# A change to a kernel

A Trainium2 kernel in Tile for eight cores. Each change is traced through the code before it is run; then its result is given, and at the end why.

## The inputs

From the reference program:

~~~python
kernel_name = 'mk_conv_preact_d2_conv_nhwc768_r4_8c146f'
_drawn_inputs = setup_float32
def setup_float32(seed: int=0):
    np.random.seed(seed)
    _w = jnp.asarray
    def _rec_inputs():
        import jax
        import jax.numpy as jnp
        _gk = jax.random.key(0)
        x = -0.0001538 + 1 * jax.random.normal(jax.random.fold_in(_gk, 1), (8, 32, 32, 192), jnp.float32)
        return x
    x = _rec_inputs()
    def _L0_conv_setup():
        import jax, jax.numpy as jnp
        import numpy as np
        DIM = 192
        NUM_HEADS = 12
        key = jax.random.key(0)
        k1, k2, k3 = jax.random.split(key, 3)
        x = jax.random.normal(k1, (8, 32, 32, DIM), dtype=jnp.float32)
        lim_qkv = float(np.sqrt(6.0 / (DIM + 3 * DIM)))
        lim_o = float(np.sqrt(6.0 / (DIM + DIM)))
        w_qkv = jax.random.uniform(k2, (DIM, 3 * DIM), jnp.float32, -lim_qkv, lim_qkv)
        w_o = jax.random.uniform(k3, (DIM, DIM), jnp.float32, -lim_o, lim_o)
        return {'x': x, 'w_qkv': w_qkv, 'w_o': w_o}
    _L0_conv_all = _L0_conv_setup()
    _L0_conv_in = {k: v for k, v in _L0_conv_all.items() if k in ('w_qkv', 'w_o')}
    del _L0_conv_all
    def _L1_conv_setup():
        import jax, jax.numpy as jnp
        import numpy as np
        DIM = 192
        NUM_BLOCKS = 4
        BLOCK = DIM // NUM_BLOCKS
        SCALE = 0.02
        def _block_mul(t, w):
            return jnp.einsum('...bd,bdk->...bk', t, w)
        key = jax.random.key(0)
        ks = jax.random.split(key, 7)
        x = jax.random.normal(ks[0], (8, 16, 16, DIM), dtype=jnp.float32)
        w1 = SCALE * jax.random.normal(ks[1], (2, NUM_BLOCKS, BLOCK, BLOCK), dtype=jnp.float32)
        b1 = SCALE * jax.random.normal(ks[2], (2, NUM_BLOCKS, BLOCK), dtype=jnp.float32)
        w2 = SCALE * jax.random.normal(ks[3], (2, NUM_BLOCKS, BLOCK, BLOCK), dtype=jnp.float32)
        b2 = SCALE * jax.random.normal(ks[4], (2, NUM_BLOCKS, BLOCK), dtype=jnp.float32)
        lim = 1.0 / np.sqrt(DIM)
        bias_w = jax.random.uniform(ks[5], (DIM, DIM), minval=-lim, maxval=lim, dtype=jnp.float32)
        bias_b = jax.random.uniform(ks[6], (DIM,), minval=-lim, maxval=lim, dtype=jnp.float32)
        return {'x': x, 'w1': w1, 'b1': b1, 'w2': w2, 'b2': b2, 'bias_w': bias_w, 'bias_b': bias_b}
    _L1_conv_all = _L1_conv_setup()
    _L1_conv_in = {k: v for k, v in _L1_conv_all.items() if k in ('w1', 'b1', 'w2', 'b2', 'bias_w', 'bias_b')}
    del _L1_conv_all
    return {'x': x, 'L0_conv_w_qkv': _L0_conv_in['w_qkv'], 'L0_conv_w_o': _L0_conv_in['w_o'], 'L1_conv_w1': _L1_conv_in['w1'], 'L1_conv_b1': _L1_conv_in['b1'], 'L1_conv_w2': _L1_conv_in['w2'], 'L1_conv_b2': _L1_conv_in['b2'], 'L1_conv_bias_w': _L1_conv_in['bias_w'], 'L1_conv_bias_b': _L1_conv_in['bias_b']}
def setup_float32(seed=0):
    import zlib
    import numpy as np
    out = dict(_drawn_inputs(seed))
    spreads = {}
    factors = {'L1_conv_w1': 3.392, 'L1_conv_b1': 8.0, 'L1_conv_w2': 2.739}
    for name, (base, spread) in spreads.items():
        noise = np.random.default_rng([zlib.crc32(name.encode()), seed]).standard_normal(out[name].shape)
        drawn = base * np.exp(spread * noise) if base else spread * noise
        out[name] = jnp.asarray(drawn.astype(out[name].dtype))
    for name, factor in factors.items():
        out[name] = (out[name] * factor).astype(out[name].dtype)
    return out
def setup_inputs():
    return {k: jnp.asarray(v).astype(jnp.bfloat16) for k, v in setup_float32(0).items()}
~~~

## The kernel

This version passes the check below.

~~~python
from collections import deque
import contextlib
import ml_dtypes
import numpy as np
import concourse.bass as bass
import concourse.tile as tile
from concourse import mybir
from concourse.libnrt import PhysicalAddress, get_dma_mask_from_physical, logical_to_physical_core_id
BF = mybir.dt.bfloat16
F32 = mybir.dt.float32
U32 = mybir.dt.uint32
ACT = mybir.ActivationFunctionType
ALU = mybir.AluOpType
RG = [list(range(8))]
PIECES = [(0, 2), (2, 3), (3, 4)]
def input_shard_spec():
    return {"x": (("core_a", "core_b", "hbm"), None, None, None)}
def _consts():
    p = np.arange(128)[:, None]
    a = np.arange(4)[None, :]
    tok = p * 4 + a
    h, w = tok // 32, tok % 32
    ke = np.arange(272)
    kh = np.concatenate([2 * (ke // 17), 2 * (ke // 17) + 1])
    kw = np.concatenate([ke % 17, ke % 17])
    th = 2 * np.pi * ((h[:, :, None] * kh + w[:, :, None] * kw) % 32) / 32.0
    fwd = np.concatenate([np.cos(th), -np.sin(th)], axis=2) / 32.0
    c = np.where((kw == 0) | (kw == 16), 1.0, 2.0) / 32.0
    thi = th.transpose(2, 1, 0).reshape(544, 512)
    ire = c[:, None] * np.cos(thi)
    iim = -c[:, None] * np.sin(thi)
    inv = np.zeros((128, 9, 512))
    for par in range(2):
        o = 272 * par
        for j in range(2):
            inv[:, 4 * par + j] = ire[o + j * 128:o + (j + 1) * 128]
            inv[:, 4 * par + 2 + j] = iim[o + j * 128:o + (j + 1) * 128]
        inv[64 * par:64 * par + 16, 8] = ire[o + 256:o + 272]
        inv[64 * par + 32:64 * par + 48, 8] = iim[o + 256:o + 272]
    bf = ml_dtypes.bfloat16
    ident = np.eye(128).astype(bf)
    g = np.kron(np.eye(16), np.ones((6, 6)) / 6144.0).astype(np.float32)
    return fwd.astype(bf), inv.astype(bf), ident, g
def kernel(tc, ins, outs):
    nc = tc.nc
    x = ins["x"]
    out = outs[0]
    fwd_np, inv_np, id_np, g_np = _consts()
    fwd_d = nc.inline_tensor(fwd_np, name="c_fwd")
    inv_d = nc.inline_tensor(inv_np, name="c_inv")
    id_d = nc.inline_tensor(id_np, name="c_id")
    g_d = nc.inline_tensor(g_np, name="c_g")
    V, S, P, T = nc.vector, nc.scalar, nc.gpsimd, nc.tensor
    W, NCH = 256, 4
    with contextlib.ExitStack() as es:
        es.enter_context(tc.manual_schedule(engines={mybir.EngineType.PE}))
        cst = es.enter_context(tc.sbuf_pool(name="cst", bufs=1))
        ppool = es.enter_context(tc.sbuf_pool(name="pp", bufs=8))
        wk = es.enter_context(tc.sbuf_pool(name="wk", bufs=2))
        xs = cst.tile([128, 8, 192], BF, name="xs")
        xsv = xs[:].rearrange("p (a s) c -> p s a c", s=2)
        xv = x[:, :, :, :].flatten().rearrange("(s p a c) -> s p a c", s=2, p=128, a=4)
        nc.sync.dma_start(out=xsv[:, 0], in_=xv[0])
        nc.scalar.dma_start(out=xsv[:, 1], in_=xv[1])
        ident = cst.tile([128, 128], BF, name="ident")
        nc.sync.dma_start(out=ident[:], in_=id_d[:, :])
        wqkv = cst.tile([96, 2, 576], BF, name="wqkv")
        nc.scalar.dma_start(out=wqkv[:], in_=ins["L0_conv_w_qkv"][:, :].rearrange("(a p) n -> p a n", p=96))
        gm = cst.tile([96, 96], F32, name="gm")
        nc.sync.dma_start(out=gm[:], in_=g_d[:, :])
        wo = cst.tile([96, 2, 192], BF, name="wo")
        nc.sync.dma_start(out=wo[:], in_=ins["L0_conv_w_o"][:, :].rearrange("(a p) n -> p a n", p=96))
        bw = cst.tile([96, 2, 192], BF, name="bw")
        nc.sync.dma_start(out=bw[:], in_=ins["L1_conv_bias_w"][:, :].rearrange("(a p) n -> p a n", p=96))
        w1bd = cst.tile([96, 2, 3, 96], BF, name="w1bd")
        w2bd = cst.tile([96, 2, 2, 96], BF, name="w2bd")
        wqp = cst.tile([96, 2, 12, 32], BF, name="wqp")
        wkp = cst.tile([96, 2, 12, 32], BF, name="wkp")
        V.memset(wkp[:].bitcast(U32), 0)
        V.memset(wqp[:].bitcast(U32), 0)
        ones = cst.tile([128, 1], BF, name="ones")
        V.memset(ones[:], 1.0)
        warm = cst.tile([128, 512], BF, name="warm")
        P.memset(warm[:].bitcast(U32), 0)
        P.memset(w1bd[:].bitcast(U32), 0)
        P.memset(w2bd[:].bitcast(U32), 0)
        for hf in range(2):
            for b in range(2):
                sl = slice(48 * b, 48 * b + 48)
                nc.sync.dma_start(out=w1bd[sl, hf, 0:2, sl], in_=ins["L1_conv_w1"][:, 2 * hf + b, :, :].rearrange("r d k -> d r k"))
                nc.sync.dma_start(out=w2bd[sl, hf, :, sl], in_=ins["L1_conv_w2"][:, 2 * hf + b, :, :].rearrange("r d k -> d r k"))
        b1 = cst.tile([96, 2, 2], BF, name="b1")
        b2c = cst.tile([96, 2, 2], BF, name="b2c")
        for hf in range(2):
            nc.sync.dma_start(out=b1[:, :, hf:hf + 1], in_=ins["L1_conv_b1"][:, 2 * hf:2 * hf + 2, :].rearrange("r b k -> (b k) r").unsqueeze(2))
            nc.sync.dma_start(out=b2c[:, :, hf:hf + 1], in_=ins["L1_conv_b2"][:, 2 * hf:2 * hf + 2, :].rearrange("r b k -> (b k) r").unsqueeze(2))
        brow = cst.tile([97, 2, 2, 96], BF, name="brow")
        nc.sync.dma_start(out=brow[96:97, :, :, :], in_=ins["L1_conv_b2"][:, :, :].rearrange("r (h b) k -> h r (b k)", h=2).unsqueeze(0))
        bbrow = cst.tile([97, 192], BF, name="bbrow")
        nc.sync.dma_start(out=bbrow[96:97, :], in_=ins["L1_conv_bias_b"][:].unsqueeze(0))
        fwd = cst.tile([128, 4, 1088], BF, name="fwd")
        inv = cst.tile([128, 9, 512], BF, name="inv")
        for t in range(0, 4, 2):
            nc.sync.dma_start(out=fwd[:, t:t + 2, :], in_=fwd_d[:, t:t + 2, :])
        nc.sync.dma_start(out=inv[:], in_=inv_d[:, :, :])
        for hf in range(2):
            P.tensor_copy(wkp[:, hf, :, 0:16], wqkv[:, hf, 192:384].rearrange("p (h d) -> p h d", h=12))
        for hf in range(2):
            P.tensor_copy(wqp[:, hf, :, 0:16], wqkv[:, hf, 0:192].rearrange("p (h d) -> p h d", h=12))
        vaug = cst.tile([128, 8, 12, 17], BF, name="vaug")
        V.memset(vaug[:, :, :, 16:17], 1.0)
        mhalf = cst.tile([96, 2], F32, name="mhalf")
        P.memset(mhalf[:], -0.5)
        xT = cst.tile([96, 2, 1024], BF, name="xT")
        xn = cst.tile([96, 2, 1024], BF, name="xn")
        qT = cst.tile([128, 3, 1024], BF, name="qT")
        kT = cst.tile([128, 3, 1024], BF, name="kT")
        x1 = cst.tile([128, 8, 192], BF, name="x1")
        x1T = cst.tile([97, 2, 1024], BF, name="x1T")
        P.memset(x1T[96:97, :, :].bitcast(U32), 0x3F803F80)
        r1 = cst.tile([97, 2, 560], BF, name="r1")
        i1 = cst.tile([96, 2, 560], BF, name="i1")
        P.memset(r1[0:96, :, 544:560], 0.0)
        P.memset(r1[96:97, :, :].bitcast(U32), 0x3F803F80)
        P.memset(i1[:, :, 544:560], 0.0)
        sums = cst.tile([96, 2, 2, NCH], F32, name="sums")
        def rstd_from(gs, name):
            var = wk.tile([96, 2, 1], F32, name=f"var{name}", bufs=1)
            V.tensor_tensor(var[:], gs[:, :, 0:1], gs[:, :, 0:1], ALU.mult)
            V.tensor_tensor(var[:], gs[:, :, 1:2], var[:], ALU.subtract)
            V.tensor_scalar(var[:], var[:], 0.0, 1e-5, ALU.max, ALU.add)
            rs = wk.tile([96, 2], F32, name=f"rs{name}", bufs=1)
            P.tensor_tensor(rs[:], var[:].rearrange("p a b -> p (a b)"), mhalf[:], ALU.pow)
            return rs
        def qk_proj(dst, wp, g, c0, c1, ps, eng):
            n = c1 - c0
            for hf in range(2):
                T.matmul(ps[:, 0:n], wp[:, hf, 4 * g:4 * g + 4, :].rearrange("p h d -> p (h d)"), xn[:, hf, c0:c1], start=hf == 0, stop=hf == 1)
            if eng == 0:
                V.tensor_copy(dst[:, g, c0:c1], ps[:, 0:n])
            else:
                S.copy(dst[:, g, c0:c1], ps[:, 0:n])
        with tc.psum_pool(name="ps0", bufs=1) as ps0:
            wm = ps0.tile([128, 512], F32, name="wm")
            for _ in range(7):
                T.matmul(wm[:], warm[:, 0:128], warm[:], start=True, stop=True)
            xTp = [ps0.tile([96, 1024], BF, name=f"xTp{hf}") for hf in range(2)]
            xsq = wk.tile([128, 8, 192], BF, name="xsq", bufs=1)
            sv = xsq[:].rearrange("p (a s) c -> p s a c", s=2)
            V.tensor_tensor(sv[:, 0], xsv[:, 0], xsv[:, 0], ALU.mult)
            V.tensor_tensor(sv[:, 1], xsv[:, 1], xsv[:, 1], ALU.mult)
            stp = ps0.tile([96, 2, 2], F32, name="stp")
            us = [0, 2, 4, 6, 1, 3, 5, 7]
            for i, u in enumerate(us):
                for hf in range(2):
                    T.transpose(xTp[hf][:, u * 128:(u + 1) * 128], xs[:, u, hf * 96:(hf + 1) * 96], ident[:])
            for i, u in enumerate(us):
                for hf in range(2):
                    cs = slice(hf * 96, (hf + 1) * 96)
                    T.matmul(stp[:, hf, 0:1], xs[:, u, cs], ones[:], start=i == 0 and hf == 0, stop=False, skip_group_check=True)
                    T.matmul(stp[:, hf, 1:2], xsq[:, u, cs], ones[:], start=False, stop=i == 7 and hf == 1, skip_group_check=True)
            st1 = wk.tile([96, 2, 2], F32, name="st1", bufs=1)
            V.tensor_copy(st1[:], stp[:])
            gp = ps0.tile([96, 2, 2], F32, name="gp")
            T.matmul(gp[:].rearrange("p a b -> p (a b)"), gm[:], st1[:].rearrange("p a b -> p (a b)"), start=True, stop=True)
            gs1 = wk.tile([96, 2, 2], F32, name="gs1", bufs=1)
            V.tensor_copy(gs1[:], gp[:])
            rs1 = rstd_from(gs1, "1")
            for c in range(2):
                for hf in range(2):
                    sl = slice(c * 512, (c + 1) * 512)
                    S.copy(xT[:, hf, sl], xTp[hf][:, sl])
            for c in range(2):
                for hf in range(2):
                    sl = slice(c * 512, (c + 1) * 512)
                    V.tensor_scalar(xn[:, hf, sl], xT[:, hf, sl], gs1[:, hf, 0:1], rs1[:, hf:hf + 1], ALU.subtract, ALU.mult)
            for _ in range(5):
                T.matmul(wm[:], warm[:, 0:128], warm[:], start=True, stop=True)
            qk_proj(kT, wkp, 0, 0, 512, ps0.tile([128, 512], F32, name="k0a"), 0)
            qk_proj(qT, wqp, 0, 0, 256, ps0.tile([128, 512], F32, name="q0a"), 1)
            qk_proj(kT, wkp, 0, 512, 1024, ps0.tile([128, 512], F32, name="k0b"), 0)
        part = cst.tile([96, 2, 4, 272], F32, name="part")
        pbf = cst.tile([96, 2, 4, 272], BF, name="pbf")
        xf = cst.tile([96, 2, 4, 272], BF, name="xf")
        w2cr = cst.tile([97, 2, 192], BF, name="w2cr")
        w2ci = cst.tile([96, 2, 192], BF, name="w2ci")
        bwT = cst.tile([96, 2, 192], BF, name="bwT")
        b1f = cst.tile([96, 2, 2], F32, name="b1f")
        psA = es.enter_context(tc.psum_pool(name="psA", bufs=1, reuse_waits="tile"))
        psM = es.enter_context(tc.psum_pool(name="psM", bufs=1, reuse_waits="tile"))
        def mbank(k):
            pool, tag = ((psM, "m"), (psA, "av"))[k]
            return pool.tile([128, 512], F32, name="mb", tag=tag)
        def v_proj(tp, k):
            ps = mbank(k)[:, 0:384].rearrange("p (t n) -> p t n", t=2)
            for i in range(2):
                t = 2 * tp + i
                for hf in range(2):
                    T.matmul(ps[:, i, :], xn[:, hf, t * 128:(t + 1) * 128], wqkv[:, hf, 384:576], start=hf == 0, stop=hf == 1)
            V.tensor_copy(vaug[:, 2 * tp:2 * tp + 2, :, 0:16], ps.rearrange("p t (h d) -> p t h d", h=12))
        def setup_w2(hf):
            def run():
                tp = psM.tile([96, 2, 96], BF, name="w2t", tag="m")
                for r in range(2):
                    T.transpose(tp[:, r, :], w2bd[:, hf, r, :], ident[0:96, 0:96])
                w2t = wk.tile([96, 2, 96], BF, name="w2ts", bufs=2)
                V.tensor_copy(w2t[:], tp[:])
                setup_state[hf] = w2t
            def run2():
                w2t = setup_state[hf]
                pp = psM.tile([97, 3, 96], F32, name="w2p", tag="m")
                T.matmul(pp[0:96, 0, :], w2t[:, 0, :], w2bd[:, hf, 1, :], start=True, stop=True)
                T.matmul(pp[0:96, 1, :], w2t[:, 1, :], w2bd[:, hf, 1, :], start=True, stop=True)
                T.matmul(pp[96:97, 2, :], b2c[:, 0, hf:hf + 1], w2bd[:, hf, 1, :], start=True, stop=True)
                V.tensor_copy(w2cr[0:96, hf, 0:96], w2bd[:, hf, 0, :])
                V.tensor_copy(w2cr[0:96, hf, 96:192], pp[0:96, 0, :])
                V.tensor_scalar(w2ci[:, hf, 0:96], w2bd[:, hf, 1, :], -1.0, None, ALU.mult)
                V.tensor_tensor(w2ci[:, hf, 96:192], w2bd[:, hf, 0, :], pp[0:96, 1, :], ALU.subtract)
                V.tensor_copy(w2cr[96:97, hf, 0:96], brow[96:97, hf, 0, :])
                V.tensor_tensor(w2cr[96:97, hf, 96:192], pp[96:97, 2, :], brow[96:97, hf, 1, :], ALU.add)
            return [run, run2]
        setup_state = {}
        def setup_misc():
            V.tensor_scalar(w1bd[:, :, 2, :], w1bd[:, :, 1, :], -1.0, None, ALU.mult)
            V.tensor_copy(b1f[:], b1[:])
            bp = psM.tile([96, 2, 192], BF, name="bwt", tag="m")
            for ci in range(2):
                for oi in range(2):
                    T.transpose(bp[:, ci, oi * 96:(oi + 1) * 96], bw[:, oi, ci * 96:(ci + 1) * 96], ident[0:96, 0:96])
            V.tensor_copy(bwT[:], bp[:])
        banks = [(c, g, kp, j) for c in range(NCH) for g in range(3) for kp in range(4) for j in range(4)]
        tiles = [banks[i:i + 3] for i in range(0, len(banks), 3)]
        NT = len(tiles)
        ptiles = []
        avp = {}
        fills = deque()
        def post_norm(c):
            av = avp[c][:, 0:408].rearrange("p (q h d) -> p q h d", q=2, h=12)
            rc = wk.tile([128, 2, 12, 1], F32, name="rc")
            V.reciprocal(rc[:], av[:, :, :, 16:17])
            at = wk.tile([128, 2, 192], BF, name="at")
            V.tensor_tensor(at[:].rearrange("p q (h d) -> p q h d", h=12), av[:, :, :, 0:16], rc[:].broadcast_to([128, 2, 12, 16]), ALU.mult)
            return at
        def post_tr(c, at):
            atp = psM.tile([96, 2, W], BF, name="atp", tag="m")
            for hf in range(2):
                for q in range(2):
                    T.transpose(atp[:, hf, q * 128:(q + 1) * 128], at[:, q, hf * 96:(hf + 1) * 96], ident[:])
            aT = wk.tile([96, 2, W], BF, name="aT")
            V.tensor_copy(aT[:], atp[:])
            return aT
        def post_x1(c, aT, k=0):
            xp = mbank(k)[:, 0:384].rearrange("p (q n) -> p q n", q=2)
            for q in range(2):
                for hf in range(2):
                    T.matmul(xp[:, q, :], aT[:, hf, q * 128:(q + 1) * 128], wo[:, hf, :], start=hf == 0, stop=hf == 1)
            V.tensor_tensor(x1[:, 2 * c:2 * c + 2, :], xp, xs[:, 2 * c:2 * c + 2, :], ALU.add)
            xeo = wk.tile([128, 2, 192], BF, name="xeo")
            V.tensor_tensor(xeo[:, 0, :], x1[:, 2 * c, :], x1[:, 2 * c + 1, :], ALU.add)
            V.tensor_tensor(xeo[:, 1, :], x1[:, 2 * c, :], x1[:, 2 * c + 1, :], ALU.subtract)
            return xeo
        def post_x1T(c, aT, k=0):
            xtp = mbank(k)[0:96, :].rearrange("p (o w) -> p o w", o=2)
            for oh in range(2):
                for hf in range(2):
                    T.matmul(xtp[:, oh, :], wo[:, hf, oh * 96:(oh + 1) * 96], aT[:, hf, :], start=hf == 0, stop=hf == 1)
            cs = slice(c * W, (c + 1) * W)
            for oh in range(2):
                V.scalar_tensor_tensor(x1T[0:96, oh, cs], xtp[:, oh, :], 0.0, xT[:, oh, cs], ALU.add, ALU.add, accum_out=sums[:, oh, 0, c:c + 1])
            for oh in range(2):
                sq = wk.tile([96, W], BF, name="sqs")
                if c == NCH - 1:
                    S.activation(sq[:], x1T[0:96, oh, cs], ACT.Square, accum_out=sums[:, oh, 1, c:c + 1])
                else:
                    V.scalar_tensor_tensor(sq[:], x1T[0:96, oh, cs], 0.0, x1T[0:96, oh, cs], ALU.add, ALU.mult, accum_out=sums[:, oh, 1, c:c + 1])
        def post_dft(c, xeo, hf, f):
            dp = psM.tile([96, 272], F32, name="dp", tag="m")
            T.matmul(dp[:], xeo[:, f % 2, hf * 96:(hf + 1) * 96], fwd[:, c, f * 272:(f + 1) * 272], start=True, stop=True)
            if c == 0:
                V.tensor_copy(part[:, hf, f, :], dp[:])
            else:
                dst = pbf if c == NCH - 2 else part
                V.tensor_tensor(dst[:, hf, f, :], dp[:], part[:, hf, f, :], ALU.add)
        def queue_post(c, at):
            st = {}
            fills.append(lambda: st.update(aT=post_tr(c, at)))
            fills.append(lambda: st.update(xeo=post_x1(c, st["aT"])))
            fills.append(lambda: post_x1T(c, st["aT"]))
            for hf in range(2):
                for f in range(4):
                    fills.append(lambda hf=hf, f=f: post_dft(c, st["xeo"], hf, f))
        with tc.psum_pool(name="psS", bufs=2, reuse_waits="tile") as psS:
            def emit_scores(i):
                ps = psS.tile([128, 3, 512], F32, name="sps", tag="s")
                for k in range(2):
                    for b, (c, g, kp, j) in enumerate(tiles[i]):
                        r = slice(32 * j, 32 * j + 16)
                        kt = 2 * kp + k
                        T.matmul(ps[:, b, k * W:(k + 1) * W], kT[r, g, kt * 128:(kt + 1) * 128], qT[r, g, c * W:(c + 1) * W], start=True, stop=True, tile_position=(32 * j, 0))
                pt = ppool.tile([128, 3, 2, W], BF, name="pt", tag="pt")
                S.activation(pt[:].rearrange("p a k w -> p (a k w)"), ps[:].rearrange("p a w -> p (a w)"), ACT.Exp, scale=0.25)
                ptiles.append(pt)
            def emit_av(i):
                pt = ptiles[i]
                for b, (c, g, kp, j) in enumerate(tiles[i]):
                    first = (g, kp, j) == (0, 0, 0)
                    if first:
                        avp[c] = mbank(1)
                    av = avp[c][:, 0:408].rearrange("p (q h d) -> p q h d", q=2, h=12)
                    h = 4 * g + j
                    for k in range(2):
                        kt = 2 * kp + k
                        for q in range(2):
                            T.matmul(av[:, q, h, :], pt[:, b, k, q * 128:(q + 1) * 128], vaug[:, kt, h, :],
                                     start=first and k == 0 and q == 0, stop=(g, kp, j) == (2, 3, 3) and k == 1 and q == 1, skip_group_check=True)
                    if (g, kp, j) == (2, 3, 3):
                        at = post_norm(c)
                        if c < NCH - 1:
                            queue_post(c, at)
                        else:
                            last["at"] = at
            last = {}
            early = {
                0: [lambda: v_proj(0, 0), lambda: v_proj(1, 1)],
                1: [lambda: v_proj(2, 0), lambda: v_proj(3, 1)],
                2: [lambda: qk_proj(kT, wkp, 1, 0, 512, mbank(0), 0), lambda: qk_proj(kT, wkp, 1, 512, 1024, mbank(1), 0)],
                3: [lambda: qk_proj(qT, wqp, 1, 0, 512, mbank(0), 0)],
            }
            for (d, w, g, c0) in [(kT, wkp, 2, 0), (kT, wkp, 2, 512), (qT, wqp, 2, 0), (qT, wqp, 0, 256), (qT, wqp, 0, 512), (qT, wqp, 1, 512), (qT, wqp, 2, 512)]:
                c1 = 512 if c0 < 512 else 1024
                fills.append(lambda d=d, w=w, g=g, c0=c0, c1=c1: qk_proj(d, w, g, c0, c1, mbank(0), 0))
            fills.append(setup_misc)
            for hf in range(2):
                fills.extend(setup_w2(hf))
            nav = 0
            for i in range(NT):
                emit_scores(i)
                for fn in early.get(i, []):
                    fn()
                if i >= 4:
                    n = 0
                    while nav <= i - 2 and n < 2:
                        emit_av(nav)
                        nav += 1
                        n += 1
                    if fills:
                        fills.popleft()()
            while fills:
                fills.popleft()()
            while nav < NT:
                emit_av(nav)
                nav += 1
        pid = nc.sync.partition_id()
        rcv, ys = [], []
        for (a0, a1) in PIECES:
            ys.append(cst.tile([128, 2, a1 - a0, 192], BF, name=f"y{a0}"))
            rcv.append(cst.tile([128, 7, 2, a1 - a0, 192], BF, name=f"rcv{a0}"))
            P.memset(rcv[-1][:].bitcast(U32), 0)
        psT = es.enter_context(tc.psum_pool(name="psT", bufs=6, reuse_waits="tile"))
        def tbank():
            return psT.tile([128, 512], F32, name="tb", tag="t")
        c = NCH - 1
        dps = {}
        pieces = [(hf, f) for f in (0, 2, 1, 3) for hf in range(2)]
        for (hf, f) in pieces[:6]:
            dps[hf, f] = tbank()
            T.matmul(dps[hf, f][0:96, 0:272], ident[0:96, 0:96], pbf[:, hf, f, :], start=True, stop=False)
        aT = post_tr(c, last["at"])
        xeo = post_x1(c, aT, 1)
        post_x1T(c, aT, 0)
        w1s = cst.tile([96, 2, 3, 96], BF, name="w1s")
        bwTs = cst.tile([97, 2, 192], BF, name="bwTs")
        n_ev = [0]
        def dft_last(hf, f):
            T.matmul(dps[hf, f][0:96, 0:272], xeo[:, f % 2, hf * 96:(hf + 1) * 96], fwd[:, c, f * 272:(f + 1) * 272], start=False, stop=True)
            lo = 1 if f == 0 else 0
            (S.copy if n_ev[0] % 2 else V.tensor_copy)(xf[:, hf, f, lo:], dps[hf, f][0:96, lo:272])
            if f == 0:
                V.tensor_copy(dc[:, hf, :], dps[hf, f][0:96, 0:1])
            n_ev[0] += 1
        dc = wk.tile([96, 2, 1], F32, name="dc", bufs=1)
        for (hf, f) in pieces[:6]:
            dft_last(hf, f)
        for (hf, f) in pieces[6:]:
            dps[hf, f] = tbank()
            T.matmul(dps[hf, f][0:96, 0:272], ident[0:96, 0:96], pbf[:, hf, f, :], start=True, stop=False)
            dft_last(hf, f)
        gp2 = mbank(1)[0:96, 0:16]
        T.matmul(gp2, gm[:], sums[:].rearrange("p a b c -> p (a b c)"), start=True, stop=True)
        gs2 = wk.tile([96, 2, 2], F32, name="gs2", bufs=1)
        V.tensor_reduce(gs2[:].rearrange("p a b -> p (a b)"), gp2.rearrange("p (ab c) -> p ab c", c=NCH), mybir.AxisListType.X, ALU.add)
        rs2 = rstd_from(gs2, "2")
        for hf in range(2):
            V.tensor_scalar(w1s[:, hf, :, :], w1bd[:, hf, :, :], rs2[:, hf:hf + 1], None, ALU.mult)
        V.scalar_tensor_tensor(xf[:, :, 0, 0:1], gs2[:, :, 0:1], -32.0, dc[:], ALU.mult, ALU.add)
        mneg = wk.tile([96, 2], BF, name="mneg", bufs=1)
        V.tensor_scalar(mneg[:], gs2[:, :, 0:1].rearrange("p a b -> p (a b)"), -1.0, None, ALU.mult)
        for hf in range(2):
            V.tensor_scalar(bwTs[0:96, hf, :], bwT[:, hf, :], rs2[:, hf:hf + 1], None, ALU.mult)
        def mlp1(par, hf):
            fs = slice(272 * par, 272 * par + 272)
            rp = tbank()[0:96, 0:272]
            T.matmul(rp, w1s[:, hf, 0, :], xf[:, hf, par, :], start=True, stop=False)
            T.matmul(rp, w1s[:, hf, 2, :], xf[:, hf, 2 + par, :], start=False, stop=True)
            S.activation(r1[0:96, hf, fs], rp, ACT.Relu, bias=b1f[:, 0, hf:hf + 1])
            ip = tbank()[0:96, 0:272]
            T.matmul(ip, w1s[:, hf, 1, :], xf[:, hf, par, :], start=True, stop=False)
            T.matmul(ip, w1s[:, hf, 0, :], xf[:, hf, 2 + par, :], start=False, stop=True)
            V.tensor_scalar(i1[:, hf, fs], ip, b1f[:, 1, hf:hf + 1], 0.0, ALU.add, ALU.max)
        Y = cst.tile([128, 9, 192], BF, name="Y")
        def mlp2(par, j):
            fs = slice(272 * par + j * 128, 272 * par + (j + 1) * 128)
            yp = tbank()[:, 0:384].rearrange("p (h n) -> p h n", h=2)
            for hf in range(2):
                T.matmul(yp[:, hf, :], r1[:, hf, fs], w2cr[:, hf, :], start=True, stop=False)
                T.matmul(yp[:, hf, :], i1[:, hf, fs], w2ci[:, hf, :], start=False, stop=True)
            ypv = yp.rearrange("p h (r c) -> p h r c", r=2)
            S.copy(Y[:, 4 * par + j, :].rearrange("p (h c) -> p h c", h=2), ypv[:, :, 0, :])
            V.tensor_copy(Y[:, 4 * par + 2 + j, :].rearrange("p (h c) -> p h c", h=2), ypv[:, :, 1, :])
        def mlp2_rest():
            yp = tbank()[:, 0:192].rearrange("p (h c) -> p h c", h=2)
            for par in range(2):
                fs = slice(272 * par + 256, 272 * par + 288)
                for ri in range(2):
                    q = 64 * par + 32 * ri
                    for hf in range(2):
                        T.matmul(yp[q:q + 32, hf, :], r1[:, hf, fs], w2cr[:, hf, 96 * ri:96 * ri + 96], start=True, stop=False, tile_position=(0, q))
                        T.matmul(yp[q:q + 32, hf, :], i1[:, hf, fs], w2ci[:, hf, 96 * ri:96 * ri + 96], start=False, stop=True, tile_position=(0, q))
            S.copy(Y[:, 8, :].rearrange("p (h c) -> p h c", h=2), yp)
        bx = cst.tile([128, 4, 2, 192], F32, name="bx")
        def bias_tile(a):
            bp = tbank()[:, 0:384].rearrange("p (s n) -> p s n", s=2)
            for s in range(2):
                ts = slice((2 * a + s) * 128, (2 * a + s + 1) * 128)
                T.matmul(bp[:, s, :], x1T[0:96, 0, ts], bwTs[0:96, 0, :], start=True, stop=False)
                T.matmul(bp[:, s, :], x1T[0:97, 1, ts], bwTs[0:97, 1, :], start=False, stop=True)
            V.tensor_tensor(bx[:, a, :, :], bp, x1[:, 2 * a:2 * a + 2, :], ALU.add)
        mlp1(0, 0)
        mlp1(0, 1)
        rowp = mbank(0)
        for hf in range(2):
            T.matmul(rowp[96:97, 0:192], mneg[:, hf:hf + 1], bwTs[0:96, hf, :], start=hf == 0, stop=hf == 1)
        V.tensor_tensor(bwTs[96:97, 1, :], rowp[96:97, 0:192], bbrow[96:97, :], ALU.add)
        mlp1(1, 0)
        mlp1(1, 1)
        mlp2(0, 0)
        mlp2(0, 1)
        bias_tile(0)
        mlp2(1, 0)
        mlp2(1, 1)
        mlp2_rest()
        def inv_tile(a):
            pi, (a0, a1) = next((i, pc) for i, pc in enumerate(PIECES) if pc[0] <= a < pc[1])
            ts = slice(a * 128, (a + 1) * 128)
            ep, op = tbank()[:, 0:192], tbank()[:, 0:192]
            for par, ps in ((0, ep), (1, op)):
                for j in range(4):
                    T.matmul(ps, inv[:, 4 * par + j, ts], Y[:, 4 * par + j, :], start=j == 0, stop=False)
                q = slice(64 * par, 64 * par + 64)
                T.matmul(ps, inv[q, 8, ts], Y[q, 8, :], start=False, stop=True, tile_position=(64 * par, 0))
            esb = wk.tile([128, 192], F32, name="esb")
            S.copy(esb[:], ep)
            sd = wk.tile([128, 2, 192], F32, name="sd")
            V.tensor_tensor(sd[:, 0, :], op, esb[:], ALU.add)
            V.tensor_tensor(sd[:, 1, :], esb[:], op, ALU.subtract)
            V.tensor_tensor(ys[pi][:, :, a - a0, :], sd[:], bx[:, a, :, :], ALU.add)
        for a in range(4):
            inv_tile(a)
            if a < 3:
                bias_tile(a + 1)
        ov = out[:, :, :, :].flatten().rearrange("(r s p a c) -> p r s a c", r=8, s=2, p=128, a=4)
        NP = len(PIECES)
        with tc.collective(replica_groups=RG, shared_outs=[r[:] for r in rcv], sems=NP) as cc:
            for arm in tc.SwitchCoreId([mybir.EngineType.Pool]):
                rank = arm.logical % 8
                base = arm.logical - rank
                p0 = logical_to_physical_core_id(base, arm.node_id_4)
                if rank:
                    pa = PhysicalAddress.from_phys(p0, node_id=arm.node_id_4)
                    mask = get_dma_mask_from_physical(int(arm) % 128, p0)
                    for i in range(NP):
                        cc.remote_dma(rcv[i][:, rank - 1].rearrange("p s a c -> p (s a c)"), ys[i][:].rearrange("p s a c -> p (s a c)"),
                                      remote_sem=cc.sems[i], pid=pa.pnc, routing_id=pa.rid, dma_engine_mask=mask)
                else:
                    cc.wait_entry_barrier(synchronizes=[r[:] for r in rcv])
                    tot = sum(bin(get_dma_mask_from_physical(logical_to_physical_core_id(base + r, arm.node_id_4), p0)).count("1") for r in range(1, 8))
                    for i in range(NP):
                        cc.wait_inc(cc.sems[i], tot, acquire=[rcv[i][:]])
            for i, (a0, a1) in enumerate(PIECES):
                for s in range(2):
                    nc.sync.dma_start(out=ov[:, 0, s, a0:a1, :], in_=ys[i][:, s], cond=pid == 0)
            for i, (a0, a1) in enumerate(PIECES):
                for s in range(2):
                    nc.sync.dma_start(out=ov[:, 1:8, s, a0:a1, :], in_=rcv[i][:, :, s], cond=pid == 0)
~~~

## The check

Each version is built for the chip and then run in the instruction-level simulator with its race detector on. The run must end, and the outputs must be finite and agree with the reference within bounds. A version can fail by a data race, a semaphore race, a deadlock, NaN or inf, wrong values, a read of memory that it has not written, or a refusal by the build. The simulator fills memory that was never written with NaN and refuses most reads of bytes that still belong to an earlier tile. Tile gives a tile its slot at its first write; tiles of one tag take their slots in the order in which the code first writes them, while other ready work may be reordered; a deadlock over slots is found when the kernel is built.

## Change 1, to the kernel above

~~~diff
--- before.py
+++ after.py
@@ -107,7 +107,8 @@
             P.tensor_copy(wkp[:, hf, :, 0:16], wqkv[:, hf, 192:384].rearrange("p (h d) -> p h d", h=12))
         for hf in range(2):
             P.tensor_copy(wqp[:, hf, :, 0:16], wqkv[:, hf, 0:192].rearrange("p (h d) -> p h d", h=12))
-        vaug = cst.tile([128, 8, 12, 17], BF, name="vaug")
+        vaug = cst.tile([128, 8, 12, 32], BF, name="vaug")
+        V.memset(vaug[:, :, :, 16:32].bitcast(U32), 0)
         V.memset(vaug[:, :, :, 16:17], 1.0)
         mhalf = cst.tile([96, 2], F32, name="mhalf")
         P.memset(mhalf[:], -0.5)
@@ -232,14 +233,21 @@
         tiles = [banks[i:i + 3] for i in range(0, len(banks), 3)]
         NT = len(tiles)
         ptiles = []
-        avp = {}
+        avp, ots, otp = {}, {}, {}
         fills = deque()
+        def post_otr(c, g, k=0):
+            if g == 0:
+                otp[c] = (psM, "m")[0].tile([128, 2, 3, 128], BF, name="otp", tag="m")
+            for q in range(2):
+                T.transpose(otp[c][:, q, g, :], ots[c, g][:, q * 128:(q + 1) * 128], ident[:])
         def post_norm(c):
-            av = avp[c][:, 0:408].rearrange("p (q h d) -> p q h d", q=2, h=12)
+            for g in range(3):
+                post_otr(c, g)
+            ov_ = otp[c][:].rearrange("p q g (j d) -> p q (g j) d", d=32)
             rc = wk.tile([128, 2, 12, 1], F32, name="rc")
-            V.reciprocal(rc[:], av[:, :, :, 16:17])
+            V.reciprocal(rc[:], ov_[:, :, :, 16:17])
             at = wk.tile([128, 2, 192], BF, name="at")
-            V.tensor_tensor(at[:].rearrange("p q (h d) -> p q h d", h=12), av[:, :, :, 0:16], rc[:].broadcast_to([128, 2, 12, 16]), ALU.mult)
+            V.tensor_tensor(at[:].rearrange("p q (h d) -> p q h d", h=12), ov_[:, :, :, 0:16], rc[:].broadcast_to([128, 2, 12, 16]), ALU.mult)
             return at
         def post_tr(c, at):
             atp = psM.tile([96, 2, W], BF, name="atp", tag="m")
@@ -281,9 +289,10 @@
             else:
                 dst = pbf if c == NCH - 2 else part
                 V.tensor_tensor(dst[:, hf, f, :], dp[:], part[:, hf, f, :], ALU.add)
-        def queue_post(c, at):
+        def queue_post(c):
             st = {}
-            fills.append(lambda: st.update(aT=post_tr(c, at)))
+            fills.append(lambda: st.update(at=post_norm(c)))
+            fills.append(lambda: st.update(aT=post_tr(c, st["at"])))
             fills.append(lambda: st.update(xeo=post_x1(c, st["aT"])))
             fills.append(lambda: post_x1T(c, st["aT"]))
             for hf in range(2):
@@ -303,23 +312,23 @@
             def emit_av(i):
                 pt = ptiles[i]
                 for b, (c, g, kp, j) in enumerate(tiles[i]):
-                    first = (g, kp, j) == (0, 0, 0)
-                    if first:
-                        avp[c] = mbank(1)
-                    av = avp[c][:, 0:408].rearrange("p (q h d) -> p q h d", q=2, h=12)
-                    h = 4 * g + j
-                    for k in range(2):
+                    if (kp, j) == (0, 0):
+                        avp[c, g] = mbank(1)
+                    if (kp, j) == (3, 3):
+                        done = (c, g)
+                    else:
+                        done = None
+                for k in range(2):
+                    for b, (c, g, kp, j) in enumerate(tiles[i]):
                         kt = 2 * kp + k
-                        for q in range(2):
-                            T.matmul(av[:, q, h, :], pt[:, b, k, q * 128:(q + 1) * 128], vaug[:, kt, h, :],
-                                     start=first and k == 0 and q == 0, stop=(g, kp, j) == (2, 3, 3) and k == 1 and q == 1, skip_group_check=True)
-                    if (g, kp, j) == (2, 3, 3):
-                        at = post_norm(c)
-                        if c < NCH - 1:
-                            queue_post(c, at)
-                        else:
-                            last["at"] = at
-            last = {}
+                        T.matmul(avp[c, g][32 * j:32 * j + 32, 0:W], vaug[:, kt, 4 * g + j, :], pt[:, b, k, :],
+                                 start=kt == 0, stop=kt == 7, tile_position=(0, 32 * j))
+                for b, (c, g, kp, j) in enumerate(tiles[i]):
+                    if (kp, j) == (3, 3):
+                        ots[c, g] = wk.tile([128, W], BF, name="ot", bufs=6)
+                        V.tensor_copy(ots[c, g][:], avp[c, g][:, 0:W])
+                        if g == 2 and c < NCH - 1:
+                            queue_post(c)
             early = {
                 0: [lambda: v_proj(0, 0), lambda: v_proj(1, 1)],
                 1: [lambda: v_proj(2, 0), lambda: v_proj(3, 1)],
@@ -365,7 +374,7 @@
         for (hf, f) in pieces[:6]:
             dps[hf, f] = tbank()
             T.matmul(dps[hf, f][0:96, 0:272], ident[0:96, 0:96], pbf[:, hf, f, :], start=True, stop=False)
-        aT = post_tr(c, last["at"])
+        aT = post_tr(c, post_norm(c))
         xeo = post_x1(c, aT, 1)
         post_x1T(c, aT, 0)
         w1s = cst.tile([96, 2, 3, 96], BF, name="w1s")
~~~

### Trace

**Step 1. Hunks in order.**
- `vaug` goes from last dim 17 to 32. `V.memset(vaug[:, :, :, 16:32].bitcast(U32), 0)` is added before the ones column.
- `avp, ots, otp` replace `avp`. New `post_otr` transposes three `ots[c, g]` tiles into `otp[c]`, a BF PSUM tile [128, 2, 3, 128] on psM tag "m". `post_norm` reads that tile instead of the accumulator.
- `queue_post(c)` loses `at`, and `post_norm` becomes a queued fill.
- `emit_av`: accumulators are now per `(c, g)`, each from `mbank(1)` (psA, tag "av"). The product is transposed, with `vaug` stationary and `pt` moving. The loops become k outside, b inside. Copies into `ots` (wk, 6 buffers) come after all the matmuls.
- Tail: `post_tr(c, post_norm(c))` replaces `last["at"]`.

**Step 2. `vaug` operands.** Does every byte of the wider tile get written before it is read? Columns 16:32 are zeroed as U32: 16 bf16 elements make 8 words, starting 32 bytes into a 64-byte row, so the start is aligned. The ones then overwrite column 16, a tracked overlap. `v_proj` still writes `vaug[:, 2 * tp:2 * tp + 2, :, 0:16]`, for tp 0 to 3. All 32 columns have writers, and the four `v_proj` calls sit in `early[0]` and `early[1]`, ahead of the first `emit_av` at i = 4.

**Step 3. Space.** `vaug` grows by 8·12·15·2 = 2880 bytes per partition, and `ot` adds 6·512 = 3072. The large items are `ppool` 8·3072 = 24576, `rcv` 21504, `inv` 9216, and `fwd` and `part` 8704 each. The sum of the listed tiles stays far under 208 KiB. In PSUM, `otp` takes 2·3·128·2 = 1536 bytes, within one 2 KiB bank.

**Step 4. The new AV matmul by itself.** `T.matmul(avp[c, g][32 * j:32 * j + 32, 0:W], vaug[:, kt, 4 * g + j, :], pt[:, b, k, :], ...)` has K = 128, M = 32, N = 256. The output starts at partition 32j, and the position `(0, 32 * j)` matches it. Does `start=kt == 0`, issued four times in one bank, wipe neighbouring sums? The Trainium skill's PSUM page says the clear covers the bank in only the quadrants written, and that groups in different quadrants of one bank are independent. Each j owns one quadrant, and for each j kt runs upward: kp rises over the tiles, and k = 0 precedes k = 1. The sums are therefore right as arithmetic, provided the instructions can issue.

**Step 5. How tiles cut across groups.** `banks` lists 16 entries per (c, g), from kp 0..3 and j 0..3. `tiles` takes three at a time, and 16 is not a multiple of 3.
- Tile 0: (0,0,0,0), (0,0,0,1), (0,0,0,2).
- Tile 4: entries 12, 13, 14, which are (0,0,3,0), (0,0,3,1), (0,0,3,2).
- Tile 5: entries 15, 16, 17, which are (0,0,3,3), (0,1,0,0), (0,1,0,1).
- Tile 10: entries 30, 31, 32, which are (0,1,3,2), (0,1,3,3), (0,2,0,0).
- Tile 63, the last: entries 189 to 191, all in (3,2).

Tiles 5 and 10 straddle a group boundary.

**Step 6. Slot of `avp`.** `mbank(1)` allocates from `psA`, opened as `tc.psum_pool(name="psA", bufs=1, reuse_waits="tile")`, with tag "av". That is one slot. `avp[0, 0]` is first written in `emit_av(0)`, after the early `v_proj` and `qk_proj` users of the tag, each of which ends with its own evacuation. Tiles 1 to 4 write only `avp[0, 0]`. No new "av" tile is requested there, so they run.

**Step 7. `emit_av(5)` by hand.** It is reached at i = 7: i = 4 emits 0 and 1, i = 5 emits 2 and 3, i = 6 emits 4, and i = 7 emits 5.

The first loop sets `avp[0, 1] = mbank(1)` at b = 1; the slot is not taken until a write. The matmuls then follow in code order:
- k = 0, b = 0: `avp[0, 0]`, j = 3, kt = 6.
- k = 0, b = 1: `avp[0, 1]`, j = 0, kt = 0. This is the new tile's first write.
- k = 0, b = 2: `avp[0, 1]`, j = 1, kt = 0.
- k = 1, b = 0: `avp[0, 0]`, j = 3, kt = 7, `stop=True`.
- k = 1, b = 1 and b = 2: `avp[0, 1]`.

After these comes `V.tensor_copy(ots[c, g][:], avp[c, g][:, 0:W])` for (0, 0).

Can the second matmul get the slot? The sole "av" slot belongs to `avp[0, 0]`, whose release depends on all its accessors. Two of them come later: the k = 1, b = 0 matmul and the Vector copy.

**Step 8. Could reordering save it?** The k = 1, b = 0 matmul would have to run before the new tile's first write. The kernel enters `tc.manual_schedule(engines={mybir.EngineType.PE})`, so TensorE's order is the order in the code. The second matmul waits for the copy, the copy waits for the fourth matmul, and the fourth stands behind the second on TensorE. That is a closed cycle with no other slot to break it.

The old code had no such cycle. Its b loop was outermost and called `post_norm(c)` right after the last entry of a chunk, before the next entry's `avp[c] = mbank(1)` was written.

**Step 9. Remaining places, briefly.**
- In `emit_av`, `done` is assigned and never used.
- `post_otr` transposes BF `ots` into a BF PSUM tile with 128 contiguous columns, an even count, so word pairing is clean.
- `post_norm` reads PSUM on VectorE with one PSUM input per instruction: `ov_` against `rc` in SBUF.
- Its rearrange `(g j)` merges strides 128 and 32 over 4, which is regular.
- `ots` has six slots. Three tiles serve each chunk, and the queued `post_norm` reads them a few trips later, while the next chunk produces one about every five tiles.
- The last chunk's `post_norm(c)` runs after the loop, with all three `ots` tiles written.

None of these undoes the cycle of step 8.

**Step 10. Weighing.** The arithmetic, operands and space hold. The k-outer order in `emit_av` interleaves two accumulators that share one PSUM slot at tile 5, and this is fixed by the Python emission order, not by timing. It should arise on every schedule and be found while slots are assigned. The forecast is a deadlock over the "av" slot when the kernel is built.

Verdict before the run: it deadlocks (chance of passing: 3 in 100).

### Result

The version deadlocked.

~~~text
concourse.bass_interp.DeadlockException: Deadlock detected!
Tile mb_445 (needed by I-447, InstMatmult from kernel.py::324) is waiting for a slot of tag 'av' of pool 'psA' (bufs=1); all of that tag's slots are held by mb_375.
If the tiles on a line above must be live at the same time, raise bufs= for their tag or give some of them another tag.
Core 0, ins I-448, InstMatmult from kernel.py::324 deadlocked waiting for instruction I-447, InstMatmult from kernel.py::324 to start in instruction I-448
Core 0, ins I-449, InstMatmult from kernel.py::324 deadlocked waiting for instruction I-448, InstMatmult from kernel.py::324 to start in instruction I-449
Core 0, ins I-453, InstTensorCopy from kernel.py::329 deadlocked waiting for instruction I-449, InstMatmult from kernel.py::324 to complete in instruction I-453
Core 0, ins I-455, InstMatmult from kernel.py::139 deadlocked waiting for instruction I-451, InstMatmult from kernel.py::324 to start in instruction I-455
Core 0, ins I-456, InstMatmult from kernel.py::139 deadlocked waiting for instruction I-455, InstMatmult from kernels/tile
~~~

## Trying a fix

Steps 7 and 8 found it: I-447 first writes mb_445, `avp[0, 1]`, while mb_375, `avp[0, 0]`, holds psA's "av" slot; I-449 and copy I-453 stand behind it. A repair must finish and copy one (c, g) before the next starts, keeping k outermost within each.

~~~diff
--- before.py
+++ after.py
@@ -312,18 +312,14 @@
             def emit_av(i):
                 pt = ptiles[i]
-                for b, (c, g, kp, j) in enumerate(tiles[i]):
-                    if (kp, j) == (0, 0):
+                for c, g in dict.fromkeys(e[0:2] for e in tiles[i]):
+                    run = [(b, e[2], e[3]) for b, e in enumerate(tiles[i]) if e[0:2] == (c, g)]
+                    if run[0][1:] == (0, 0):
                         avp[c, g] = mbank(1)
-                    if (kp, j) == (3, 3):
-                        done = (c, g)
-                    else:
-                        done = None
-                for k in range(2):
-                    for b, (c, g, kp, j) in enumerate(tiles[i]):
-                        kt = 2 * kp + k
-                        T.matmul(avp[c, g][32 * j:32 * j + 32, 0:W], vaug[:, kt, 4 * g + j, :], pt[:, b, k, :],
-                                 start=kt == 0, stop=kt == 7, tile_position=(0, 32 * j))
-                for b, (c, g, kp, j) in enumerate(tiles[i]):
-                    if (kp, j) == (3, 3):
+                    for k in range(2):
+                        for b, kp, j in run:
+                            kt = 2 * kp + k
+                            T.matmul(avp[c, g][32 * j:32 * j + 32, 0:W], vaug[:, kt, 4 * g + j, :], pt[:, b, k, :],
+                                     start=kt == 0, stop=kt == 7, tile_position=(0, 32 * j))
+                    if run[-1][1:] == (3, 3):
                         ots[c, g] = wk.tile([128, W], BF, name="ot", bufs=6)
                         V.tensor_copy(ots[c, g][:], avp[c, g][:, 0:W])
~~~

At tiles 5 and 10 of each chunk the old accumulator's matmuls and Vector copy now precede the new tile's first write, so the one "av" slot frees. PSUM stays at eight banks, and each j still sees kt from 0 to 7. What the deadlock may have hidden is the handling of four groups open in separate quadrants of one bank, and the bf16 rounding of sums and denominators in `ot`. Both look sound; a pass is likely. Chance of passing: 82 in 100.

The patched version passed the check.

The pass confirms that finishing and copying one (c, g) before the next lets a single "av" slot serve all accumulators, and in the simulator it clears the forecast's doubts over open quadrants and bf16 rounding. The patched version was not run on a chip. The patch cures the fault; it gives up only the k interleaving across two groups within tiles such as 5 and 10. No other printed place needs mending. Keeping k outermost within each group was a choice, not a need: with b outermost, kt would still rise for each j. A second "av" slot would also break the cycle, as the message says, but the eight PSUM banks are already in use.

## Why change 1 failed

The rule comes from the message and the code: a tag with `bufs=1` serves one tile at a time, and a tile holds its slot until its last accessor. The old tile's last matmul must therefore come before the new tile's first write in TensorE's order, and its copy out must be able to run without waiting for that write.

The original kernel kept one accumulator per chunk. A chunk has 48 entries, 16 whole tiles, so no tile mixed two accumulators.

On a chip. The build stops while the instructions are being ordered, so no program exists and nothing reaches a chip.

The trace in hindsight. Steps 7 and 8 decided it: `emit_av(5)` run by hand, then the slot, copy and TensorE order joined into a cycle. Step 9 is loose on one point: the 12 initial `fills` are used up by i = 15, so each queued `post_norm` is popped in the same trip as its chunk's last copy into `ots`, not a few trips later; six slots suffice either way.

Step 8 read TensorE's code order from the name `manual_schedule`, whose definition is not printed; the message's line that I-449 waits for I-448 to start supports it. The patched version keeps the new matmul, `vaug`, `otp` and `ots` arrangement, so steps 2 to 4 and the rest of step 9 are borne out by that pass in the simulator only.

To carry over. When accumulators become smaller and share a one-slot tag, check whether any work tile straddles two of them, and whether the old one's last matmul comes before the new one's first write in the engine's fixed order, with nothing in its copy out waiting for that write.
